# A change to a kernel

A Trainium2 kernel in Tile. Each change is traced through the code before it is run; then its result is given, and at the end why.

## The inputs

From the reference program:

~~~python
kernel_name = 'mk_conv_seq_d2_conv_nchw96_679cf8'
~~~

The reference program's inputs, by name, type and shape:

~~~text
x: float32 [32, 96, 56, 56]
L0_conv_conv_w: float32 [96, 1, 7, 7]
L0_conv_conv_b: float32 [96]
L0_conv_ln_g: float32 [96]
L0_conv_ln_b: float32 [96]
L0_conv_w1: float32 [96, 384]
L0_conv_b1: float32 [384]
L0_conv_w2: float32 [384, 96]
L0_conv_b2: float32 [96]
L0_conv_layer_scale: float32 [96, 1, 1]
L1_conv_conv_w: float32 [96, 1, 5, 5]
L1_conv_conv_b: float32 [96]
L1_conv_x_proj_w: float32 [14, 96]
L1_conv_dt_w: float32 [96, 6]
L1_conv_dt_b: float32 [96]
L1_conv_A_logs: float32 [96, 4]
L1_conv_Ds: float32 [96]
~~~

## The kernel

This version passes the check below.

~~~python
from contextlib import ExitStack
import concourse.bass as bass
import concourse.tile as tile
from concourse import mybir
from concourse._compat import with_exitstack
from concourse.masks import make_identity
F32 = mybir.dt.float32
AF = mybir.ActivationFunctionType
ALU = mybir.AluOpType
PSUM = bass.MemoryType.PSUM
DRAM = bass.MemoryType.DRAM
B, C, H, W = 32, 96, 56, 56
B2, BI = 2, 16
ROWS = B2 * H
COLS = BI * W
HALF = COLS // 2
L = H * W
F = 4 * C
N, R = 4, 6
K1, K2 = 7, 5
WP = 2 * H - 1
CH = 784
NCH = L // CH
BK = CH // 2
LN_EPS = 1e-5
EPS = 1e-9
DG = C // 3
NG = 3
@with_exitstack
def convnext_then_scan_kernel(
    ctx: ExitStack,
    tc: tile.TileContext,
    x: bass.AP,
    c1w: bass.AP,
    c1b: bass.AP,
    ln_g: bass.AP,
    ln_b: bass.AP,
    w1: bass.AP,
    b1: bass.AP,
    w2: bass.AP,
    b2: bass.AP,
    ls: bass.AP,
    c2w: bass.AP,
    c2b: bass.AP,
    xp: bass.AP,
    xpT: bass.AP,
    dtwT: bass.AP,
    dtb: bass.AP,
    alog: bass.AP,
    ds: bass.AP,
    out: bass.AP,
):
    nc = tc.nc
    const = ctx.enter_context(tc.tile_pool(name="const", bufs=1))
    dram = ctx.enter_context(tc.tile_pool(name="dram", bufs=1, space=DRAM))
    conv1_d = dram.tile([C, ROWS, COLS], F32, name="conv1_d")
    block_d = dram.tile([C, ROWS, COLS], F32, name="block_d")
    conv2_d = dram.tile([C, ROWS, COLS], F32, name="conv2_d")
    rstd_d = dram.tile([ROWS, COLS], F32, name="rstd_d")
    taps1_d = dram.tile([C, WP * K1], F32, name="taps1_d")
    taps2_d = dram.tile([C, WP * K2], F32, name="taps2_d")
    def column(src, n, name):
        t = const.tile([n, 1], F32, name=name)
        nc.sync.dma_start(t, src.rearrange("(p o) -> p o", o=1))
        return t
    def across(src, parts, n, name):
        t = const.tile([parts, n], F32, name=name)
        nc.sync.dma_start(t, src.rearrange("(o n) -> o n", o=1).to_broadcast([parts, n]))
        return t
    ident = const.tile([128, 128], F32, name="ident")
    make_identity(nc, ident)
    eps_t = const.tile([128, 1], F32, name="eps_t")
    nc.gpsimd.memset(eps_t, LN_EPS)
    lift_t = const.tile([128, 2], F32, name="lift_t")
    nc.gpsimd.memset(lift_t[:, 0:1], -EPS)
    nc.gpsimd.memset(lift_t[:, 1:2], EPS)
    c1b_t = across(c1b, ROWS, C, "c1b_t")
    c2b_t = across(c2b, ROWS, C, "c2b_t")
    g_t = column(ln_g, C, "g_t")
    lnb_t = column(ln_b, C, "lnb_t")
    b2_t = column(b2, C, "b2_t")
    ls_t = column(ls, C, "ls_t")
    ls_b = across(ls, 128, C, "ls_b")
    dtb_t = column(dtb, C, "dtb_t")
    ds_t = column(ds, C, "ds_t")
    w1_t = const.tile([C, F], F32, name="w1_t")
    nc.sync.dma_start(w1_t, w1)
    b1_t = const.tile([128, 3], F32, name="b1_t")
    nc.sync.dma_start(b1_t, b1.rearrange("(f p) -> p f", p=128))
    w2_t = const.tile([128, 3, C], F32, name="w2_t")
    nc.sync.dma_start(w2_t, w2.rearrange("(f p) c -> p f c", p=128))
    xp_t = const.tile([R, C], F32, name="xp_t")
    nc.sync.dma_start(xp_t, xp[:R, :])
    xpT_t = const.tile([C, R + 2 * N], F32, name="xpT_t")
    nc.sync.dma_start(xpT_t, xpT)
    dtwT_t = const.tile([R, C], F32, name="dtwT_t")
    nc.sync.dma_start(dtwT_t, dtwT)
    a_t = const.tile([128, NG], F32, name="a_t")
    for n in range(N):
        nc.sync.dma_start(
            a_t[n * DG : (n + 1) * DG, :],
            alog[n * C : (n + 1) * C].rearrange("(g p) -> p g", p=DG),
        )
    w1c_t = const.tile([C, F], F32, name="w1c_t")
    b1p_t = const.tile([128, 3], F32, name="b1p_t")
    b2p_t = const.tile([C, 1], F32, name="b2p_t")
    wd_t = const.tile([C, C], F32, name="wd_t")
    bcw_t = const.tile([C, 32], F32, name="bcw_t")
    pick_t = const.tile([128, 128], F32, name="pick_t")
    sel_t = const.tile([128, DG], F32, name="sel_t")
    dsm_t = const.tile([C, C], F32, name="dsm_t")
    with tc.tile_pool(name="prep", bufs=1) as prep, tc.tile_pool(
        name="prep_ps", bufs=1, space=PSUM
    ) as prep_ps:
        for taps_d, cw, k, flip in ((taps1_d, c1w, K1, False), (taps2_d, c2w, K2, True)):
            kt = prep.tile([C, k * k], F32, name=f"kt{k}")
            nc.sync.dma_start(kt, cw)
            pad = prep.tile([C, WP * k], F32, name=f"pad{k}")
            nc.vector.memset(pad, 0.0)
            at = (H - 1 - k // 2) * k
            if flip:
                for i in range(k):
                    j = k - 1 - i
                    nc.vector.tensor_copy(
                        pad[:, at + i * k : at + (i + 1) * k], kt[:, j * k : (j + 1) * k]
                    )
            else:
                nc.vector.tensor_copy(pad[:, at : at + k * k], kt)
            nc.sync.dma_start(taps_d, pad)
        cen = prep.tile([C, C], F32, name="cen")
        nc.vector.tensor_scalar(cen, ident[:C, :C], -1.0 / C, None, ALU.add)
        w1g = prep.tile([C, F], F32, name="w1g")
        nc.vector.tensor_scalar(w1g, w1_t, g_t, None, ALU.mult)
        ps = prep_ps.tile([C, 512], F32, name="ps_w1")
        nc.tensor.matmul(ps[:, :F], lhsT=cen, rhs=w1g, start=True, stop=True)
        nc.vector.tensor_copy(w1c_t, ps[:, :F])
        ps = prep_ps.tile([128, 512], F32, name="ps_b1")
        for f in range(3):
            nc.tensor.matmul(
                ps[:, f : f + 1], lhsT=w1_t[:, f * 128 : (f + 1) * 128], rhs=lnb_t,
                start=True, stop=True,
            )
        nc.vector.tensor_add(b1p_t, ps[:, :3], b1_t)
        for f in range(3):
            nc.vector.tensor_mul(w2_t[:, f, :], w2_t[:, f, :], ls_b)
        nc.vector.tensor_mul(b2p_t, b2_t, ls_t)
        ps = prep_ps.tile([C, 512], F32, name="ps_wd")
        nc.tensor.matmul(ps[:, :C], lhsT=xp_t, rhs=dtwT_t, start=True, stop=True)
        nc.vector.tensor_copy(wd_t, ps[:, :C])
        nc.vector.memset(bcw_t, 0.0)
        nc.vector.tensor_copy(bcw_t[:, : 2 * N], xpT_t[:, R:])
        nc.vector.memset(pick_t, 0.0)
        for k in range(4):
            rows = slice(32 * k, 32 * k + 2 * N)
            for n in range(N):
                at = 32 * k + (k // 2) * N + n
                nc.vector.tensor_copy(
                    pick_t[rows, n * DG : (n + 1) * DG],
                    ident[rows, at : at + 1].to_broadcast([2 * N, DG]),
                )
        for n in range(N):
            rows = slice(n * DG, (n + 1) * DG)
            nc.vector.tensor_copy(sel_t[rows], ident[rows, rows])
        nc.vector.tensor_scalar(dsm_t, ident[:C, :C], ds_t, None, ALU.mult)
        nc.scalar.activation(a_t, a_t, AF.Exp)
        nc.vector.tensor_scalar(a_t, a_t, -1.0, None, ALU.mult)
    def convolve(src, taps_d, k, pool, psum, wts, c, load):
        wt = wts[c % len(wts)]
        for j in range(B2):
            rows = slice(j * H, (j + 1) * H)
            taps = bass.AP(taps_d.tensor, taps_d.offset + c * WP * k, [[k, H], [1, H * k]])
            load.dma_start(
                wt[rows, j * H * k : (j + 1) * H * k],
                taps,
            )
        xt = pool.tile([ROWS, COLS], F32, name=f"xt{k}_{c}", tag="xt")
        nc.sync.dma_start(xt, src[c])
        xv = xt.rearrange("p (b w) -> p b w", w=W)
        wv = wt.rearrange("p (m k) -> p m k", k=k)
        ps = psum.tile([ROWS, 2, 512], F32, name=f"ps{k}_{c}", tag="ps")
        mid = k // 2
        order = [mid] + [i for i in range(k) if i != mid]
        for i, kw in enumerate(order):
            dx = kw - mid
            lo, hi = max(0, -dx), W - max(0, dx)
            for s in range(2):
                pv = ps[:, s, :HALF].rearrange("p (b w) -> p b w", w=W)
                nc.tensor.matmul(
                    pv[:, :, lo:hi],
                    lhsT=wv[:, :, kw],
                    rhs=xv[:, s * (BI // 2) : (s + 1) * (BI // 2), lo + dx : hi + dx],
                    start=(i == 0),
                    stop=(i == k - 1),
                )
        return ps
    def two(t):
        return t.rearrange("p (s q) -> p s q", s=2)
    with tc.tile_pool(name="c1", bufs=3) as pool, tc.tile_pool(
        name="c1k", bufs=1
    ) as keep, tc.tile_pool(name="c1_ps", bufs=4, space=PSUM) as psum:
        wts = [keep.tile([ROWS, ROWS * K1], F32, name=f"wt1_{i}") for i in range(3)]
        for t in wts:
            nc.vector.memset(t, 0.0)
        first = keep.tile([ROWS, COLS], F32, name="first")
        acc1 = keep.tile([ROWS, COLS], F32, name="acc1")
        acc2 = keep.tile([ROWS, COLS], F32, name="acc2")
        nc.vector.memset(acc1, 0.0)
        nc.vector.memset(acc2, 0.0)
        for c in range(C):
            ps = convolve(x, taps1_d, K1, pool, psum, wts, c, nc.sync)
            ht = first if c == 0 else pool.tile([ROWS, COLS], F32, name=f"ht_{c}", tag="ht")
            nc.scalar.activation(
                two(ht), ps[:, :, :HALF], AF.Identity, bias=c1b_t[:, c : c + 1], scale=1.0
            )
            nc.gpsimd.dma_start(conv1_d[c], ht)
            if c:
                dt = pool.tile([ROWS, COLS], F32, name=f"dt_{c}", tag="dt")
                nc.vector.tensor_sub(dt, ht, first)
                nc.vector.tensor_add(acc1, acc1, dt)
                nc.scalar.activation(dt, dt, AF.Square)
                nc.vector.tensor_add(acc2, acc2, dt)
        sq = keep.tile([ROWS, COLS], F32, name="sq")
        nc.vector.tensor_mul(sq, acc1, acc1)
        nc.vector.scalar_tensor_tensor(
            acc2, in0=sq, scalar=-1.0 / C, in1=acc2, op0=ALU.mult, op1=ALU.add
        )
        nc.vector.tensor_scalar(acc2, acc2, 1.0 / C, 0.0, ALU.mult, ALU.max)
        nc.scalar.activation(acc2, acc2, AF.Sqrt, bias=eps_t[:ROWS], scale=1.0)
        nc.vector.reciprocal(acc1, acc2)
        nc.sync.dma_start(rstd_d, acc1)
    with tc.tile_pool(name="mlp", bufs=3) as pool, tc.tile_pool(
        name="mlp_h", bufs=3, space=PSUM
    ) as ps_h, tc.tile_pool(name="mlp_o", bufs=1, space=PSUM) as ps_o:
        for row in range(ROWS):
            j, m = divmod(row, H)
            xrow = j * H + H - 1 - m
            ht = pool.tile([C, COLS], F32, name=f"h_{row}", tag="h")
            nc.sync.dma_start(ht, conv1_d[:, row, :])
            rt = pool.tile([C, COLS], F32, name=f"r_{row}", tag="r")
            nc.sync.dma_start(rt, rstd_d[row : row + 1, :].to_broadcast([C, COLS]))
            xt = pool.tile([C, COLS], F32, name=f"x_{row}", tag="x")
            nc.sync.dma_start(xt, x[:, xrow, :])
            nc.vector.tensor_mul(ht, ht, rt)
            gs = []
            for f in range(3):
                ph = ps_h.tile([128, 2, 512], F32, name=f"ph_{row}_{f}", tag="ph")
                for s in range(2):
                    nc.tensor.matmul(
                        ph[:, s, :HALF],
                        lhsT=w1c_t[:, f * 128 : (f + 1) * 128],
                        rhs=ht[:, s * HALF : (s + 1) * HALF],
                        start=True,
                        stop=True,
                    )
                gt = pool.tile([128, COLS], F32, name=f"g_{row}_{f}", tag="g", bufs=6)
                nc.scalar.activation(
                    two(gt), ph[:, :, :HALF], AF.Gelu, bias=b1p_t[:, f : f + 1], scale=1.0
                )
                gs.append(gt)
            po = ps_o.tile([C, 2, 512], F32, name=f"po_{row}", tag="po")
            for f in range(3):
                for s in range(2):
                    nc.tensor.matmul(
                        po[:, s, :HALF],
                        lhsT=w2_t[:, f, :],
                        rhs=gs[f][:, s * HALF : (s + 1) * HALF],
                        start=(f == 0),
                        stop=(f == 2),
                    )
            ot = pool.tile([C, COLS], F32, name=f"o_{row}", tag="o")
            nc.vector.scalar_tensor_tensor(
                two(ot), in0=po[:, :, :HALF], scalar=b2p_t, in1=two(xt), op0=ALU.add, op1=ALU.add
            )
            nc.gpsimd.dma_start(block_d[:, row, :], ot)
    with tc.tile_pool(name="c2", bufs=3) as pool, tc.tile_pool(
        name="c2k", bufs=1
    ) as keep, tc.tile_pool(name="c2_ps", bufs=4, space=PSUM) as psum:
        wts = [keep.tile([ROWS, ROWS * K2], F32, name=f"wt2_{i}") for i in range(3)]
        for t in wts:
            nc.vector.memset(t, 0.0)
        for c in range(C):
            ps = convolve(block_d, taps2_d, K2, pool, psum, wts, c, nc.sync)
            st = pool.tile([ROWS, COLS], F32, name=f"st_{c}", tag="st")
            nc.scalar.activation(
                two(st), ps[:, :, :HALF], AF.Silu, bias=c2b_t[:, c : c + 1], scale=1.0
            )
            nc.gpsimd.dma_start(conv2_d[c], st)
    with tc.tile_pool(name="sc", bufs=2) as pool, tc.tile_pool(
        name="sc_k", bufs=1, space=PSUM
    ) as ps_k, tc.tile_pool(name="sc_ps", bufs=2, space=PSUM) as ps_bc, tc.tile_pool(
        name="sc_y", bufs=1, space=PSUM
    ) as ps_y:
        pin = tc.keep_in_program_order
        pv = ps_k.tile([128, 1024], F32, name="pv")
        nc.vector.memset(pv, 0.0)
        zero = pv[:, 1023:1024].to_broadcast([128, CH])
        run = pv[:, :CH]
        steps = B * NCH
        units = steps * NG
        xts: dict = {}
        dus: dict = {}
        bns: dict = {}
        bts: dict = {}
        cts: dict = {}
        reps: dict = {}
        ready: dict = {}
        done: dict = {}
        pys: dict = {}
        carry: dict = {}
        def load(b):
            j, i = divmod(b, BI)
            xt = pool.tile([C, L], F32, name=f"xs_{b}", tag="xs", bufs=3)
            pin(nc.sync.dma_start(
                xt.rearrange("p (h w) -> p h w", w=W),
                conv2_d[:, j * H : (j + 1) * H, i * W : (i + 1) * W],
            ))
            xts[b] = xt
        def tokens(k):
            b, q = divmod(k, NCH)
            return xts[b][:, q * CH : (q + 1) * CH]
        def product(ps, wt, xt, start=True, stop=True):
            for s in range(2):
                pin(nc.tensor.matmul(
                    ps[:, s, :BK], lhsT=wt, rhs=xt[:, s * BK : (s + 1) * BK],
                    start=start, stop=stop,
                ))
        def delta(k):
            pz = ps_bc.tile([128, 2, 512], F32, name=f"pz_{k}", tag="bc")
            product(pz[:C], wd_t, tokens(k))
            du = pool.tile([C, 2, CH], F32, name=f"du_{k}", tag="du", bufs=5)
            o, z = two(du[:, 0, :]), pz[:C, :, :BK]
            pin(nc.scalar.activation(o, z, AF.Softplus, bias=dtb_t, scale=1.0))
            dus[k] = du
        def rows_bc(k):
            pn = ps_bc.tile([128, 2, 512], F32, name=f"pn_{k}", tag="bc")
            for i in range(4):
                at = (i % 2) * BK
                pin(nc.tensor.matmul(
                    pn[32 * i : 32 * i + 32, 0, :BK], lhsT=bcw_t, rhs=tokens(k)[:, at : at + BK],
                    start=True, stop=True, tile_position=(0, 32 * i),
                ))
            bn = pool.tile([128, BK], F32, name=f"bn_{k}", tag="bn", bufs=5)
            pin(nc.scalar.copy(bn, pn[:, 0, :BK]))
            bns[k] = bn
        def delta_x(k):
            pin(nc.gpsimd.tensor_mul(dus[k][:, 1, :], dus[k][:, 0, :], tokens(k)))
        def spread_bc(k):
            bn = bns.pop(k)
            pk = [ps_bc.tile([128, 2, 512], F32, name=f"pk_{k}_{i}", tag="bc") for i in range(2)]
            for i in range(4):
                rows = slice(32 * i, 32 * i + 2 * N)
                pin(nc.tensor.matmul(
                    pk[i // 2][:, i % 2, :BK], lhsT=pick_t[rows], rhs=bn[rows],
                    start=True, stop=True, tile_position=(32 * i, 0),
                ))
            bt = pool.tile([128, CH], F32, name=f"bt_{k}", tag="bt", bufs=2)
            ct = pool.tile([128, CH], F32, name=f"ct_{k}", tag="ct", bufs=3)
            pin(nc.scalar.copy(two(bt), pk[0][:, :, :BK]))
            pin(nc.scalar.copy(two(ct), pk[1][:, :, :BK]))
            bts[k], cts[k] = bt, ct
        def spread_du(i):
            k, g = divmod(i, NG)
            rep = pool.tile([128, 2, CH], F32, name=f"rep_{i}", tag="rep", bufs=4)
            for n in range(N):
                pin(nc.sync.dma_start(
                    rep[n * DG : (n + 1) * DG], dus[k][g * DG : (g + 1) * DG]
                ))
            reps[i] = rep
        def decay(i):
            k, g = divmod(i, NG)
            da = pool.tile([128, CH], F32, name=f"da_{i}", tag="da", bufs=5)
            pin(nc.scalar.activation(da, reps[i][:, 0, :], AF.Exp, scale=a_t[:, g : g + 1]))
            pin(nc.scalar.activation(da, da, AF.Relu, bias=lift_t[:, 0:1], scale=1.0))
            pin(nc.scalar.activation(da, da, AF.Identity, bias=lift_t[:, 1:2], scale=1.0))
            ready[i] = da
        def drive(i):
            ut = pool.tile([128, CH], F32, name=f"u_{i}", tag="u", bufs=5)
            pin(nc.gpsimd.tensor_mul(ut, reps.pop(i)[:, 1, :], bts[i // NG]))
            ready[i] = ready[i], ut
        def scan(i):
            k, g = divmod(i, NG)
            q = k % NCH
            da, ut = ready.pop(i)
            pin(nc.vector.tensor_tensor_scan(
                run, da, zero, carry["p", g] if q else 1.0 / EPS, ALU.mult, ALU.add
            ))
            if q < NCH - 1:
                cp = pool.tile([128, 1], F32, name=f"cp_{i}", tag=f"cp{g}")
                pin(nc.vector.tensor_copy(cp, run[:, CH - 1 : CH]))
                carry["p", g] = cp
            pin(nc.vector.scalar_tensor_tensor(
                run, in0=run, scalar=1.0, in1=ut, op0=ALU.min, op1=ALU.mult
            ))
            ht = pool.tile([128, CH], F32, name=f"hs_{i}", tag="hs", bufs=5)
            pin(nc.vector.tensor_tensor_scan(
                ht, da, run, carry["h", g] if q else 0.0, ALU.mult, ALU.add
            ))
            carry["h", g] = ht[:, CH - 1 : CH]
            done[i] = ht
        def weigh(i):
            hc = pool.tile([128, CH], F32, name=f"hc_{i}", tag="hc", bufs=3)
            pin(nc.gpsimd.tensor_mul(hc, done.pop(i), cts[i // NG]))
            done[i] = hc
        def gather(i):
            k, g = divmod(i, NG)
            if g == 0:
                pys[k] = ps_y.tile([C, 2, 512], F32, name=f"py_{k}", tag="py")
                product(pys[k], dsm_t, tokens(k), stop=False)
            hc = done.pop(i)
            for s in range(2):
                pin(nc.tensor.matmul(
                    pys[k][g * DG : (g + 1) * DG, s, :BK], lhsT=sel_t,
                    rhs=hc[:, s * BK : (s + 1) * BK], start=False, stop=True,
                    tile_position=(0, g * DG),
                ))
        def store(k):
            b, q = divmod(k, NCH)
            yt = pool.tile([C, CH], F32, name=f"y_{k}", tag="y")
            pin(nc.scalar.copy(two(yt), pys.pop(k)[:, :, :BK]))
            pin(nc.sync.dma_start(out[b, :, q * CH : (q + 1) * CH], yt))
        PER = NCH * NG
        for i in range(-9, units + 3):
            b, at = divmod(i + 9, PER)
            if b < B:
                if at == 0:
                    if b == 0:
                        load(0)
                        load(1)
                    for q in range(2):
                        delta(b * NCH + q)
                if at == 1:
                    for q in range(2, NCH):
                        delta(b * NCH + q)
                    for q in range(2):
                        rows_bc(b * NCH + q)
                if at == 2:
                    for q in range(2, NCH):
                        rows_bc(b * NCH + q)
                if at == 8 and b + 2 < B:
                    load(b + 2)
            if 0 <= i - 1 < units:
                weigh(i - 1)
            if b < B and 1 <= at <= NCH:
                delta_x(b * NCH + at - 1)
            if 0 <= i + 6 < units:
                spread_du(i + 6)
            if 0 <= i + 3 < units:
                decay(i + 3)
            if (i + 4) % NG == 0 and 0 <= (i + 4) // NG < steps:
                spread_bc((i + 4) // NG)
            if 0 <= i + 3 < units:
                drive(i + 3)
            if i >= 2 and (i - 2) % NG == NG - 1:
                store((i - 2) // NG)
            if 0 <= i < units:
                scan(i)
            if 0 <= i - 1 < units:
                gather(i - 1)
def kernel(**inputs):
    import numpy as np
    import concourse.bacc as bacc
    from concourse.bass_utils import run_bass_kernel_spmd
    v = {k: np.asarray(a) for k, a in inputs.items()}
    laid = {
        "x": v["x"].reshape(B2, BI, C, H, W).transpose(2, 0, 3, 1, 4).reshape(C, ROWS, COLS),
        "c1w": v["L0_conv_conv_w"].reshape(C, K1 * K1),
        "c1b": v["L0_conv_conv_b"],
        "ln_g": v["L0_conv_ln_g"],
        "ln_b": v["L0_conv_ln_b"],
        "w1": v["L0_conv_w1"],
        "b1": v["L0_conv_b1"],
        "w2": v["L0_conv_w2"],
        "b2": v["L0_conv_b2"],
        "ls": v["L0_conv_layer_scale"].reshape(C),
        "c2w": v["L1_conv_conv_w"].reshape(C, K2 * K2),
        "c2b": v["L1_conv_conv_b"],
        "xp": v["L1_conv_x_proj_w"],
        "xpT": v["L1_conv_x_proj_w"].T,
        "dtwT": v["L1_conv_dt_w"].T,
        "dtb": v["L1_conv_dt_b"],
        "alog": v["L1_conv_A_logs"].T.reshape(N * C),
        "ds": v["L1_conv_Ds"],
    }
    nc = bacc.Bacc("TRN2", target_bir_lowering=False, num_devices=1)
    arrays, args = {}, []
    for name, a in laid.items():
        a = np.ascontiguousarray(a)
        arrays[f"in_{name}_dram"] = a
        args.append(
            nc.dram_tensor(
                f"in_{name}_dram", a.shape, mybir.dt.from_np(a.dtype), kind="ExternalInput"
            ).ap()
        )
    args.append(nc.dram_tensor("out_0_dram", (B, C, L), F32, kind="ExternalOutput").ap())
    with tile.TileContext(nc) as tc:
        convnext_then_scan_kernel(tc, *args)
    r = run_bass_kernel_spmd(nc, [arrays], core_ids=[0])
    return r.results[0]["out_0_dram"].reshape(B, C, H, W)
~~~

## The check

Each version is built for the chip and then run in the instruction-level simulator with its race detector on. The run must end, and the outputs must be finite and agree with the reference within bounds. A version can fail by a data race, a semaphore race, a deadlock, NaN or inf, wrong values, a read of memory that it has not written, or a refusal by the build. The simulator fills memory that was never written with NaN and refuses most reads of bytes that still belong to an earlier tile. Tile gives a tile its slot at its first write; tiles of one tag take their slots in the order in which the code first writes them, while other ready work may be reordered; a deadlock over slots is found when the kernel is built.

## Change 1, to the kernel above

~~~diff
--- before.py
+++ after.py
@@ -20,6 +20,7 @@
 K1, K2 = 7, 5
 WP = 2 * H - 1
 CH = 784
+NI = 4
 NCH = L // CH
 BK = CH // 2
 LN_EPS = 1e-5
@@ -306,44 +307,55 @@
         ready: dict = {}
         done: dict = {}
         pys: dict = {}
-        carry: dict = {}
-        def load(b):
+        pzs: dict = {}
+        carry_p = pool.tile([128, NI * NG], F32, name="carry_p", bufs=1)
+        carry_h = pool.tile([128, NI * NG], F32, name="carry_h", bufs=1)
+        def place(k):
+            p, i = divmod(k, NI)
+            return p // NCH * NI + i, p % NCH
+        def load(p):
+            b, q = place(p * NI)
             j, i = divmod(b, BI)
-            xt = pool.tile([C, L], F32, name=f"xs_{b}", tag="xs", bufs=3)
+            hq = H // NCH
+            xt = pool.tile([C, hq, NI * W], F32, name=f"xs_{p}", tag="xs", bufs=3)
             pin(nc.sync.dma_start(
-                xt.rearrange("p (h w) -> p h w", w=W),
-                conv2_d[:, j * H : (j + 1) * H, i * W : (i + 1) * W],
+                xt,
+                conv2_d[:, j * H + q * hq : j * H + (q + 1) * hq, i * W : (i + NI) * W],
             ))
-            xts[b] = xt
-        def tokens(k):
-            b, q = divmod(k, NCH)
-            return xts[b][:, q * CH : (q + 1) * CH]
-        def product(ps, wt, xt, start=True, stop=True):
+            xts[p] = xt
+        def tokens(k, s):
+            p, i = divmod(k, NI)
+            hh = H // NCH // 2
+            rows = slice(s * hh, (s + 1) * hh) if s is not None else slice(None)
+            return xts[p][:, rows, i * W : (i + 1) * W]
+        def half(ps, s):
+            return ps[:, s, :BK].rearrange("p (h w) -> p h w", w=W)
+        def product(ps, wt, k, start=True, stop=True):
             for s in range(2):
                 pin(nc.tensor.matmul(
-                    ps[:, s, :BK], lhsT=wt, rhs=xt[:, s * BK : (s + 1) * BK],
-                    start=start, stop=stop,
+                    half(ps, s), lhsT=wt, rhs=tokens(k, s), start=start, stop=stop
                 ))
+        def delta_in(k):
+            pzs[k] = ps_bc.tile([128, 2, 512], F32, name=f"pz_{k}", tag="bc")
+            product(pzs[k][:C], wd_t, k)
         def delta(k):
-            pz = ps_bc.tile([128, 2, 512], F32, name=f"pz_{k}", tag="bc")
-            product(pz[:C], wd_t, tokens(k))
             du = pool.tile([C, 2, CH], F32, name=f"du_{k}", tag="du", bufs=5)
-            o, z = two(du[:, 0, :]), pz[:C, :, :BK]
+            o, z = two(du[:, 0, :]), pzs.pop(k)[:C, :, :BK]
             pin(nc.scalar.activation(o, z, AF.Softplus, bias=dtb_t, scale=1.0))
             dus[k] = du
         def rows_bc(k):
             pn = ps_bc.tile([128, 2, 512], F32, name=f"pn_{k}", tag="bc")
             for i in range(4):
-                at = (i % 2) * BK
                 pin(nc.tensor.matmul(
-                    pn[32 * i : 32 * i + 32, 0, :BK], lhsT=bcw_t, rhs=tokens(k)[:, at : at + BK],
+                    half(pn[32 * i : 32 * i + 32], 0), lhsT=bcw_t, rhs=tokens(k, i % 2),
                     start=True, stop=True, tile_position=(0, 32 * i),
                 ))
             bn = pool.tile([128, BK], F32, name=f"bn_{k}", tag="bn", bufs=5)
             pin(nc.scalar.copy(bn, pn[:, 0, :BK]))
             bns[k] = bn
         def delta_x(k):
-            pin(nc.gpsimd.tensor_mul(dus[k][:, 1, :], dus[k][:, 0, :], tokens(k)))
+            d, u = (dus[k][:, i, :].rearrange("p (h w) -> p h w", w=W) for i in range(2))
+            pin(nc.gpsimd.tensor_mul(u, d, tokens(k, None)))
         def spread_bc(k):
             bn = bns.pop(k)
             pk = [ps_bc.tile([128, 2, 512], F32, name=f"pk_{k}_{i}", tag="bc") for i in range(2)]
@@ -367,45 +379,49 @@
                 ))
             reps[i] = rep
         def decay(i):
-            k, g = divmod(i, NG)
             da = pool.tile([128, CH], F32, name=f"da_{i}", tag="da", bufs=5)
+            g = i % NG
             pin(nc.scalar.activation(da, reps[i][:, 0, :], AF.Exp, scale=a_t[:, g : g + 1]))
+            ready[i] = da
+        def clamp(i):
+            da = ready[i]
             pin(nc.scalar.activation(da, da, AF.Relu, bias=lift_t[:, 0:1], scale=1.0))
             pin(nc.scalar.activation(da, da, AF.Identity, bias=lift_t[:, 1:2], scale=1.0))
-            ready[i] = da
         def drive(i):
             ut = pool.tile([128, CH], F32, name=f"u_{i}", tag="u", bufs=5)
             pin(nc.gpsimd.tensor_mul(ut, reps.pop(i)[:, 1, :], bts[i // NG]))
             ready[i] = ready[i], ut
         def scan(i):
             k, g = divmod(i, NG)
-            q = k % NCH
+            (b, q), col = place(k), k % NI * NG + g
             da, ut = ready.pop(i)
             pin(nc.vector.tensor_tensor_scan(
-                run, da, zero, carry["p", g] if q else 1.0 / EPS, ALU.mult, ALU.add
+                run, da, zero, carry_p[:, col : col + 1] if q else 1.0 / EPS, ALU.mult, ALU.add
             ))
             if q < NCH - 1:
-                cp = pool.tile([128, 1], F32, name=f"cp_{i}", tag=f"cp{g}")
-                pin(nc.vector.tensor_copy(cp, run[:, CH - 1 : CH]))
-                carry["p", g] = cp
+                pin(nc.vector.tensor_copy(carry_p[:, col : col + 1], run[:, CH - 1 : CH]))
             pin(nc.vector.scalar_tensor_tensor(
                 run, in0=run, scalar=1.0, in1=ut, op0=ALU.min, op1=ALU.mult
             ))
-            ht = pool.tile([128, CH], F32, name=f"hs_{i}", tag="hs", bufs=5)
+            ht = pool.tile([128, CH], F32, name=f"hs_{i}", tag="hs", bufs=3)
             pin(nc.vector.tensor_tensor_scan(
-                ht, da, run, carry["h", g] if q else 0.0, ALU.mult, ALU.add
+                ht, da, run, carry_h[:, col : col + 1] if q else 0.0, ALU.mult, ALU.add
             ))
-            carry["h", g] = ht[:, CH - 1 : CH]
             done[i] = ht
         def weigh(i):
+            k, g = divmod(i, NG)
+            q, col = place(k)[1], k % NI * NG + g
             hc = pool.tile([128, CH], F32, name=f"hc_{i}", tag="hc", bufs=3)
-            pin(nc.gpsimd.tensor_mul(hc, done.pop(i), cts[i // NG]))
+            ht = done.pop(i)
+            pin(nc.gpsimd.tensor_mul(hc, ht, cts[k]))
+            if q < NCH - 1:
+                pin(nc.gpsimd.tensor_copy(carry_h[:, col : col + 1], ht[:, CH - 1 : CH]))
             done[i] = hc
         def gather(i):
             k, g = divmod(i, NG)
             if g == 0:
                 pys[k] = ps_y.tile([C, 2, 512], F32, name=f"py_{k}", tag="py")
-                product(pys[k], dsm_t, tokens(k), stop=False)
+                product(pys[k], dsm_t, k, stop=False)
             hc = done.pop(i)
             for s in range(2):
                 pin(nc.tensor.matmul(
@@ -414,48 +430,52 @@
                     tile_position=(0, g * DG),
                 ))
         def store(k):
-            b, q = divmod(k, NCH)
+            b, q = place(k)
             yt = pool.tile([C, CH], F32, name=f"y_{k}", tag="y")
             pin(nc.scalar.copy(two(yt), pys.pop(k)[:, :, :BK]))
             pin(nc.sync.dma_start(out[b, :, q * CH : (q + 1) * CH], yt))
-        PER = NCH * NG
-        for i in range(-9, units + 3):
-            b, at = divmod(i + 9, PER)
-            if b < B:
-                if at == 0:
-                    if b == 0:
-                        load(0)
-                        load(1)
-                    for q in range(2):
-                        delta(b * NCH + q)
-                if at == 1:
-                    for q in range(2, NCH):
-                        delta(b * NCH + q)
-                    for q in range(2):
-                        rows_bc(b * NCH + q)
-                if at == 2:
-                    for q in range(2, NCH):
-                        rows_bc(b * NCH + q)
-                if at == 8 and b + 2 < B:
-                    load(b + 2)
-            if 0 <= i - 1 < units:
-                weigh(i - 1)
-            if b < B and 1 <= at <= NCH:
-                delta_x(b * NCH + at - 1)
-            if 0 <= i + 6 < units:
-                spread_du(i + 6)
-            if 0 <= i + 3 < units:
-                decay(i + 3)
-            if (i + 4) % NG == 0 and 0 <= (i + 4) // NG < steps:
-                spread_bc((i + 4) // NG)
-            if 0 <= i + 3 < units:
-                drive(i + 3)
-            if i >= 2 and (i - 2) % NG == NG - 1:
-                store((i - 2) // NG)
+        def at_step(i, fn):
+            if i % NG == 0 and 0 <= i // NG < steps:
+                fn(i // NG)
+        def at_unit(i, fn):
             if 0 <= i < units:
-                scan(i)
-            if 0 <= i - 1 < units:
-                gather(i - 1)
+                fn(i)
+        PER = NI * NG
+        PC = steps // NI
+        for i in range(-10, units + 3):
+            p, at = divmod(i + 10, PER)
+            first = p * NI
+            if at == 8 and p + 2 < PC:
+                load(p + 2)
+            at_unit(i + 6, spread_du)
+            if i >= 2:
+                at_step(i - 4, store)
+            at_unit(i - 1, weigh)
+            if p < PC and at == 0:
+                if p == 0:
+                    load(0)
+                    load(1)
+                delta_in(first)
+                delta_in(first + 1)
+            at_step(i + 4, spread_bc)
+            at_unit(i + 3, decay)
+            if p < PC and at == 1:
+                delta(first)
+                delta(first + 1)
+                delta_in(first + 2)
+                delta_in(first + 3)
+            at_unit(i + 3, clamp)
+            if p < PC and at == 1:
+                delta(first + 2)
+                delta(first + 3)
+            if p < PC and 1 <= at <= NI:
+                delta_x(first + at - 1)
+            if p < PC and 2 <= at <= 3:
+                rows_bc(first + 2 * at - 4)
+                rows_bc(first + 2 * at - 3)
+            at_unit(i + 3, drive)
+            at_unit(i, scan)
+            at_unit(i - 1, gather)
 def kernel(**inputs):
     import numpy as np
     import concourse.bacc as bacc
~~~

### Trace

1. The diff, in its order.
   - `NI = 4` is added.
   - New names are `pzs`, `carry_p` and `carry_h` (both [128, 12], bufs=1), and `place`. `load` now brings one quarter of four images as a [96, 14, 224] tile in tag `xs`, bufs=3.
   - `tokens`, `half` and `product` become 3-D views.
   - `delta` is split: `delta_in(k)` writes `pz_k` (tag `bc`) on TensorE, and `delta(k)` reads it on ScalarE.
   - `rows_bc` and `delta_x` get the new views.
   - `decay` is split into `decay` and `clamp`.
   - `scan` uses columns of `carry_p` and `carry_h`. `hs` drops from 5 slots to 3.
   - `weigh` adds a GpSimd copy into `carry_h`.
   - `store` uses `place`. The main loop is reordered and starts at i = -10, with PER = 12 and PC = 32.

2. `load`/`place`. For p=0, `place(0)` gives b=0, q=0. For p=5, `place(20)` gives p//4*4 = 4, q=1. For p=31 it gives b=28, q=3. In the last case j=1 and i=12, so the columns are 12*56 to 16*56 = 896, which is in bounds, and the rows are 56+42 to 56+56 = 112. A tile row is 14*224*4 = 12544 bytes, equal to the old L*4 = 12544. Shapes match on both sides of the DMA.

3. Operands. `tokens(k, s)` is [96, 7, 56], which is 392 elements, and `half(ps, s)` is [.., 7, 56] over BK = 392. The output stays inside one bank. `delta_x` pairs [96, 14, 56] with views of CH = 784. Token order within the quarter is row-major over 14 rows, so `out[b, :, q*784:(q+1)*784]` is the right place. The new GpSimd copy touches SBUF only.

4. Carries. Column `k % 4 * 3 + g` gives 12 distinct columns, and the same column returns 12 units later, for the same image with q+1. `carry_p` is written in the scan of q=0 before q=1 reads it. `carry_h` for unit i is written in `weigh(i)` at iteration i+1 and read by `scan(i+12)`. With q=0 neither is read, so no unwritten bytes are used.

5. Does `hs` with 3 slots hold? `scan(i)` takes the slot of unit i-3, whose readers are both in `weigh(i-3)`, in iteration i-2. The old view into `ht` as a carry is gone, so 3 slots are enough.

6. `du` (5 slots). At i=3, `delta(4..7)` write `du_4` to `du_7`. `du_7` needs the slot of `du_2`, whose last reader is `spread_du(8)` at i=2. That comes earlier. `bn`: `rows_bc(7)` at i=5 needs `bn_2`, popped by `spread_bc(2)` at i=2, also earlier.

7. `xs`. `load(p+2)` at i=12p-2 takes the slot of p-1, whose last reader is the product in `gather(12p-3)`, at the end of the same iteration. Can the sync queue then block that gather? The product needs the `py` slot, released by ScalarE's copy in `store(4p-2)`. That copy needs a `y` slot, freed by a store DMA issued two steps before. Neither waits for a DMA behind the load on the sync queue, so this closes if pinning orders each engine's own queue.

8. Now the PSUM tag `bc`. `ps_bc` has bufs=2, and each [128, 2, 512] fp32 tile is 4096 bytes, i.e. 2 banks. With `pv` (2 banks) and `py` (2 banks) the total is 2+2+4 = 8 banks, so exactly two `bc` tiles can be live. Users are `pz_k`, `pn_k`, and `pk_k_0`/`pk_k_1`.

9. First trips. At i=-10, `delta_in(0)` and `delta_in(1)` write `pz_0` and `pz_1`, filling both slots. `at_step(-6, spread_bc)` does nothing because the step is negative. At i=-9, `delta(0)` and `delta(1)` read and free them, then `delta_in(2)`, `delta_in(3)`, `delta(2)`, `delta(3)` follow. `spread_bc` does not fire at i=-9, since the argument is -5. At i=-8 and -7, `rows_bc` writes and evacuates one `pn` at a time. At i=-4, `spread_bc(0)` finds both slots drained by earlier readers. Prologue clean.

10. Second period. At i=2, divmod(12, 12) gives p=1, at=0 and first=4. In code order the body runs `delta_in(4)`, `delta_in(5)`, then `at_step(i + 4, spread_bc)` with argument 6, and 6 % 3 == 0, so `spread_bc(2)`. Who frees the slots of `pz_4` and `pz_5`? Their only readers are the Softplus activations in `delta(4)` and `delta(5)`, under `at == 1`, i.e. i=3. Between them and here stands `spread_bc(2)`, whose first matmul writes `pk_2_0` in tag `bc`, which has no third slot.

11. Could the scheduler move `delta(4)` ahead? Every instruction here goes through `pin`, which is `tc.keep_in_program_order`. On ScalarE the code order is the two copies of `spread_bc(2)` (`two(bt)` from `pk[0]`, `two(ct)` from `pk[1]`), then decay, and only then the Softplus of `delta(4)`. The cycle:
    - the `pk_2_0` matmul waits for a `bc` slot;
    - that slot is released only by the Softplus of `pz_4` or `pz_5`;
    - the Softplus is held behind the ScalarE copy of `pk[0]`;
    - that copy reads what the blocked matmul must write.

    Allocating `pk` before the `pz` pair is excluded too: tiles of a tag are first written in code order, and the TensorE matmuls are pinned in the same order.

12. Is it only this trip? A later period has i = 12p-10, so i+4 = 12p-6 is always divisible by 3. The same collision occurs at every p from 1 to 31. In the old body `delta` wrote and read its `pz` inside one call, so no two `pz` tiles stayed open across `spread_bc`.

13. Remaining places. `rep` (4 slots): `spread_du(i+6)` takes the slot of unit i+2, whose `drive` was at i-1. `ct` (3 slots): `spread_bc(k)` at i=3k-4 needs `weigh(3k-7)`, at i=3k-6. `clamp` follows `decay` of the same unit and precedes `drive`, which turns `ready[i]` into a pair. None of these fails.

14. Weighing. Addresses, carries and values hold. The one fault is the slot cycle on `bc` at i=2, certain on every schedule that respects the pins. It should be met while the kernel is built, before any value is computed. The forecast is a deadlock.

Verdict before the run: it deadlocks (chance of passing: 4 in 100).

### Result

The version deadlocked.

~~~text
DeadlockException: Deadlock detected!
Tile pk_2_0_8342 (needed by I-8344, InstMatmult from kernel.py::364) is waiting for a slot of tag 'bc' of pool 'sc_ps' (bufs=2); all of that tag's slots are held by pz_4_8336, pz_5_8339.
Tile rep_9_8365 (needed by I-8366, InstDMACopy from kernel.py::377) is waiting for a slot of tag 'rep' of pool 'sc' (bufs=4); all of that tag's slots are held by rep_5_8267, rep_6_8288, rep_7_8304, rep_8_8328.
If the tiles on a line above must be live at the same time, raise bufs= for their tag or give some of them another tag.
  line 515, in kernel: with tile.TileContext(nc) as tc:
~~~

## Trying a fix

Steps 10 and 11 found this: pz_4 and pz_5 hold both bc slots while pk_2_0 waits, with their Softplus pinned later. The rep_9 line follows: decay(5), pinned behind the blocked bt copy, keeps drive(5) from freeing rep_5. Spreading before delta_in breaks the cycle.

~~~diff
--- before.py
+++ after.py
@@ -452,4 +452,5 @@
                 at_step(i - 4, store)
             at_unit(i - 1, weigh)
+            at_step(i + 4, spread_bc)
             if p < PC and at == 0:
                 if p == 0:
@@ -458,5 +459,4 @@
                 delta_in(first)
                 delta_in(first + 1)
-            at_step(i + 4, spread_bc)
             at_unit(i + 3, decay)
             if p < PC and at == 1:
~~~

At i=2 both pk tiles are written and copied before pz_4 and pz_5 take their slots. No spread_bc fires at i=3, where those are read before pz_6 and pz_7. The bc total stays two. The remaining risk is the load at i=10, which waits for the product in gather(9) of that same iteration; that product needs nothing queued behind the load, so a second deadlock is unlikely. Chance of passing: 88 in 100.

The patched version passed the check.

The run confirms that the new order closes the slot cycle, with no further fault that this check finds; the patched version was not run on a chip. The patch cures the fault and gives up starting `pz_4` before the spread. Two wordings are loose: "keeps drive(5) from freeing rep_5", though `decay(5)` itself reads `rep_5` and `drive(5)` needs no `da`; and "both pk tiles are written and copied before", though `pz_4` needs only the copy of `pk_2_0`.

## Why change 1 failed

Tiles of one tag take their slots in the order in which the code first writes them, so a tile may stay open across other code only if its reader does not stand behind work that needs its slot. The rule comes from the stated Tile behaviour. Before the change the single call of `delta` protected these lines: it wrote and read its tile with no other `bc` tile first written in between.

On a chip. The build stops while the instructions are being ordered, so no program exists and nothing reaches a chip.

On a chip. The build stops while the instructions are being ordered, so no program exists and nothing reaches a chip.

The trace in hindsight. Steps 10 and 11 decided it, and the counts in them hold. Step 11 reads the meaning of `tc.keep_in_program_order` from its name, and step 7 assumes the same; the message agrees with the cycle of step 11. Step 13 clears `rep` on its own count, and the second line of the message does not contradict it, because that wait follows from the first cycle. The patched version keeps the `hs`, `du`, carry and `xs` arrangements, so the doubts of steps 4 to 7 closed correctly as far as the check goes.

To carry over. When a change splits a produce-and-consume call so that a tile stays live across other code, list every tile of the same tag first written in between and count them against the tag's slots. Where the slots run out, check whether the reader that frees one waits, through a pin or through its data, for an instruction needing one of those tiles.
